# A change to a kernel

A Trainium2 kernel in raw Bass. Each change is traced through the code before it is run; then its result is given, and at the end why.

## The inputs

From the reference program:

~~~python
kernel_name = 'mk_gnn_resnorm_d2_gnn_r16_554ca6'
~~~

The reference program's inputs, by name, type and shape:

~~~text
x: float32 [6250, 256]
src: int32 [100000]
dst: int32 [100000]
edge_type_3: int32 [100000]
node_type_4: int32 [6250]
L0_gnn_W: float32 [256, 256]
L1_gnn_W_Q: float32 [3, 4, 8, 32, 32]
L1_gnn_W_K: float32 [3, 4, 8, 32, 32]
L1_gnn_W_V: float32 [3, 4, 8, 32, 32]
L1_gnn_W_E: float32 [3, 3, 8, 32, 32]
L1_gnn_mu: float32 [3, 8, 3]
L1_gnn_Wo: float32 [3, 256, 256]
L1_gnn_bo: float32 [3, 256]
L1_gnn_ln1_g: float32 [3, 256]
L1_gnn_ln1_b: float32 [3, 256]
L1_gnn_ln2_g: float32 [3, 256]
L1_gnn_ln2_b: float32 [3, 256]
L1_gnn_w1: float32 [3, 256, 1024]
L1_gnn_b1: float32 [3, 1024]
L1_gnn_w2: float32 [3, 1024, 256]
L1_gnn_b2: float32 [3, 256]
L1_gnn_out_g: float32 [256]
L1_gnn_out_b: float32 [256]
~~~

## The kernel

This version passes the check below. Parts that the changes do not touch are left out, as marked.

~~~python
import concourse.bass as bass
from concourse import mybir
from contextlib import ExitStack
F32 = mybir.dt.float32
I32 = mybir.dt.int32
BF16 = mybir.dt.bfloat16
U8 = mybir.dt.uint8
ALU = mybir.AluOpType
ACT = mybir.ActivationFunctionType
AX = mybir.AxisListType
PE_ENGINE = mybir.EngineType.PE
DVE_ENGINE = mybir.EngineType.DVE
ACT_ENGINE = mybir.EngineType.Activation
P = 128
N, E, D = 6250, 100000, 256
LAYERS, HEADS, HD = 3, 8, 32
NODE_TYPES, EDGE_TYPES = 4, 3
HIDDEN = 4 * D
WINDOWS = 50
# ... lines 20 to 23 left out
TILES = 16
DUOS = TILES // 2
NT = 832
BLOCKS = NT // TILES
PAIRS = NT // 2
RING = 16
# ... lines 30 to 33 left out
TURN_BANKS, IOTA_BANK = 2, 2
assert E // P + WINDOWS <= NT and N <= TYPE_STEP and NPAD < NOWHERE and NT % (2 * TILES) == 0 and TURNS % 2 == 0 and ROUNDS == TURNS
CHUNKS = -(-(NT + 1) // P)
# ... lines 37 to 42 left out
UROW = HEADS * UHEAD
# ... lines 44 to 48 left out
MARKS = CHUNKS * P // TILES
LOT = 8
LOT_DUOS = LOT // 2
# ... lines 52 to 60 left out
def need(eng, sem, value):
    if isinstance(value, int) and value <= 0:
        return
    eng.wait_ge(sem, value)
# ... lines 65 to 69 left out
def end_phase(nc, sems):
    engines = (nc.sync, nc.scalar, nc.vector, nc.tensor)
    for k, s in enumerate(sems):
# ... lines 73 to 85 left out
def reciprocal_sqrt(v, value, root, bits, half, done, count):
    at = [count]
    def then(inst):
        at[0] += 1
        inst.then_inc(done, 1)
        v.wait_ge(done, at[0])
# ... lines 92 to 99 left out
def constants(nc, g):
    with ExitStack() as ctx:
# ... lines 102 to 108 left out
        loaded = ctx.enter_context(nc.semaphore("const_loaded"))
        turned = ctx.enter_context(nc.semaphore("const_turned"))
        whole = N // P
        with nc.Block() as block:
# ... lines 113 to 120 left out
            def _(t):
                t.wait_ge(made, 6)
                t.wait_ge(masks, 3)
                t.transpose(g.ps[:, 0, 0:WINDOWS], type_rows_f[:], g.ident[0:WINDOWS, 0:WINDOWS]).then_inc(turned, 1)
            @block.gpsimd
            def _(pool):
                nc.gpsimd.memset(g.ident[:], 0.0).then_inc(made, 1)
# ... lines 128 to 131 left out
                nc.gpsimd.affine_select(out=g.tile_hot[:], in_=g.tile_hot[:], compare_op=ALU.is_ge, fill=0.0,
                                        base=0, pattern=[[-HEADS, TILES]], channel_multiplier=1).then_inc(made, 1)
# ... lines 134 to 138 left out
                nc.gpsimd.iota(diff[:], [[-1, P]], P, 1).then_inc(made, 1)
            @block.vector
            def _(v):
# ... lines 142 to 147 left out
                v.tensor_single_scalar(diff[:], diff[:], HEADS - 1, ALU.bitwise_and).then_inc(masks, 1)
                v.wait_ge(masks, 1)
                v.tensor_single_scalar(g.same_head[:], diff[:], 0, ALU.is_equal).then_inc(masks, 1)
                v.tensor_scalar(g.minus_ident[:], g.ident[:], -1.0, None, ALU.mult)
                v.tensor_copy(g.ident_b[:], g.ident[:])
# ... lines 153 to 157 left out
                for k in range(NODE_TYPES):
                    v.tensor_scalar(g.type_hot[:, :, k], type_col[:], float(k), None, ALU.is_equal)
        end_phase(nc, [made, masks, cleared, loaded, turned])
def index_tiles(nc, g):
    with ExitStack() as ctx:
        def sb(name, shape, dt=F32):
            return ctx.enter_context(nc.sbuf_tensor(name, shape, dt))
        def sem(name):
            s = ctx.enter_context(nc.semaphore(name))
            sems.append(s)
            return s
        sems = []
# ... lines 170 to 178 stand in the diff
        limit_col = sb("ix_limit_col", [P, 1])
        tile_iota = sb("ix_tile_iota", [P, CHUNKS])
        low = sb("ix_low", [P, CHUNKS, WINDOWS])
        first = sb("ix_first", [P, 1])
        probe = sb("ix_probe", [P, 1], I32)
        probed_rows = sb("ix_probed_rows", [P, P], I32)
# ... lines 185 to 187 left out
        end_col = sb("ix_end_col", [P, 1])
        end_diag = sb("ix_end_diag", [P, WINDOWS])
        work = sb("ix_work", [P, 12, WINDOWS])
        ints = sb("ix_ints", [P, WINDOWS], I32)
        mask = sb("ix_mask", [P, CHUNKS, WINDOWS])
# ... lines 193 to 199 stand in the diff
        listed = sb("ix_listed", [P, CHUNKS, 2 * P])
# ... lines 201 to 224 stand in the diff
        low_ready, low_counted, probe_ready, probed, end_ready, end_spread = (
            sem("ix_low_ready"), sem("ix_low_counted"), sem("ix_probe_ready"), g.probed, sem("ix_end_ready"),
            sem("ix_end_spread"))
        vec, base_ready, wdiag_ready, wrow_spread, wrow_copied = (
            sem("ix_vec"), sem("ix_base_ready"), sem("ix_wdiag_ready"), sem("ix_wrow_spread"), sem("ix_wrow_copied"))
# ... lines 230 to 244 stand in the diff
        tail = E // P - full * P
        rest = E % P
        with nc.Block() as block:
            @block.sync
            def _(sp):
                for a, src in enumerate((g.dst, g.src, g.edge_type)):
                    done = loaded if a == 0 else loaded_rest
                    sp.dma_start(raw[:, a, 0:full, :], src[0:full * P * P].rearrange("(c s e) -> s c e", c=full, s=P)).then_inc(done, 16)
                    if a == 0:
                        sp.wait_ge(cleared, 2)
                    sp.dma_start(raw[0:tail, a, full, :], src[full * P * P:E - rest].rearrange("(s e) -> s e", e=P)).then_inc(done, 16)
                    sp.dma_start(raw[tail:tail + 1, a, full, 0:rest], src[E - rest:E].rearrange("(s e) -> s e", s=1)).then_inc(done, 16)
                sp.wait_ge(loaded, 48)
                sp.dma_start(g.dst_d.rearrange("(c s) e -> s c e", s=P), raw[:, 0]).then_inc(rowed, 16)
                sp.wait_ge(packed, 1)
                sp.dma_start(g.pack_d[:, 0:P].rearrange("(c s) e -> s c e", s=P), pack[:]).then_inc(tabled, 16)
                sp.dma_start(g.pack_d[0:P - 1, P:2 * P], pack[1:P, 0, :]).then_inc(tabled, 16)
                sp.dma_start(g.pack_d[P - 1:(CHUNKS - 1) * P + P - 1, P:2 * P].rearrange("(c s) e -> s c e", s=P),
                             pack[:, 1:CHUNKS, :]).then_inc(tabled, 16)
# ... lines 264 to 275 left out
                sp.dma_start(g.key_d.rearrange("(c p) e -> p c e", p=P), key_row[:]).then_inc(stored, 16)
# ... lines 277 to 279 left out
            def _(pool):
                nc.gpsimd.iota(raw[:, 1, full, :], [[1, P]], 0, 0).then_inc(cleared, 1)
                nc.gpsimd.iota(limit_row[:], [[P, WINDOWS]], P, 0, allow_small_or_imprecise_dtypes=True)
                nc.gpsimd.iota(limit_col[:], [[0, 1]], P, P, allow_small_or_imprecise_dtypes=True)
                nc.gpsimd.iota(tile_iota[:], [[P, CHUNKS]], 0, 1, allow_small_or_imprecise_dtypes=True).then_inc(iotas, 1)
                pool.wait_ge(rowed, 16)
                pool.wait_ge(probe_ready, 1)
                nc.gpsimd.indirect_dma_start(probed_rows[:], None, g.dst_d, bass.IndirectOffsetOnAxis(probe[:], 0)).then_inc(probed, 16)
                pool.wait_ge(tabled, 48)
                pool.wait_ge(base_ready, 1)
# ... lines 290 to 296 stand in the diff
                    for j in range(2):
                        fetch_source(nc, g, n, j, g.idx_x[:, 2 * n + j:2 * n + j + 1])
            @block.tensor
            def _(t):
                t.wait_ge(low_ready, 1)
                for c in range(CHUNKS):
                    mm = t.matmul(ps[0:WINDOWS, 0, K_COL], low[:, c, :], g.ones[:, 0:1], start=c == 0, stop=c == CHUNKS - 1)
                mm.then_inc(low_counted, 1)
# ... lines 305 to 307 left out
                for c in range(CHUNKS):
                    mm = t.matmul(ps[:, 4 + c // 4, (c % 4) * P:(c % 4 + 1) * P], g.ones[:], wdiag[:, c, :], start=True, stop=True)
                mm.then_inc(wrow_spread, 1)
                for c in range(CHUNKS):
                    t.wait_ge(place_ready, c + 1)
# ... lines 313 to 341 stand in the diff
                    tr.then_inc(idx_turned, 1)
# ... lines 343 to 354 stand in the diff
                act.wait_ge(x_in, 16 * (-(-whole // (2 * CHUNK)) + 1))
                act.wait_ge(scales_ready, 1)
                for k in range(1, WINDOWS // CHUNK, 2):
                    for w in range(k * CHUNK, (k + 1) * CHUNK):
                        d = act.activation(x_rows[:, w, :], x_rows[:, w, :], ACT.Copy, scale=g.dis[:, w:w + 1])
                    d.then_inc(scaled_too, 1)
                act.wait_ge(idx_turned, 2)
                act.copy(g.idx_kv[:, 0:512], ps[:, 2, :])
                act.copy(g.idx_kv[:, 512:NT], ps[:, 3, 0:NT - 512])
            @block.vector
            def _(v):
                steps = [0]
                def then(inst):
                    steps[0] += 1
                    inst.then_inc(vec, 1)
                    v.wait_ge(vec, steps[0])
# ... lines 371 to 382 stand in the diff
                shape = [P, CHUNKS, WINDOWS]
                v.tensor_tensor(low[:], sample_f[:, :, None].to_broadcast(shape), limit_row[:, None, :].to_broadcast(shape),
                                ALU.is_lt).then_inc(low_ready, 1)
                v.tensor_single_scalar(low_bits[:], raw[:, 0], P - 1, ALU.bitwise_and)
                v.wait_ge(loaded_rest, 96)
                then(v.scalar_tensor_tensor(out=pack[:], in0=raw[:, 2], scalar=float(TYPE_STEP), in1=raw[:, 1], op0=ALU.mult, op1=ALU.add))
                v.scalar_tensor_tensor(out=pack[:], in0=pack[:], scalar=float(P), in1=low_bits[:], op0=ALU.mult, op1=ALU.add).then_inc(packed, 1)
# ... lines 390 to 396 left out
                then(v.scalar_tensor_tensor(out=end_col[:], in0=first[:], scalar=float(P), in1=count_col[:], op0=ALU.mult, op1=ALU.add))
                v.tensor_scalar(end_diag[:], g.ident[:, 0:WINDOWS], end_col[:], None, ALU.mult).then_inc(end_ready, 1)
# ... lines 399 to 421 left out
                v.tensor_single_scalar(base_row[:], base[:], 7, ALU.arith_shift_right).then_inc(base_ready, 1)
# ... lines 423 to 427 left out
                v.tensor_scalar(tv[:, WIN_P], tv[:, WIN], float(P), None, ALU.mult)
                then(v.tensor_scalar(tv[:, BEYOND], tile_iota[:], float(NT), None, ALU.is_ge))
                then(v.tensor_tensor(tv[:, WIN_NEXT], tv[:, WIN], tv[:, BEYOND], ALU.add))
                for c in range(CHUNKS):
                    d = v.tensor_scalar(wdiag[:, c, :], g.ident[:], tv[:, WIN_NEXT, c:c + 1], None, ALU.mult)
                d.then_inc(wdiag_ready, 1)
                for c in range(CHUNKS):
                    v.tensor_scalar(spare[:, c, :], g.iota[:], tv[:, LIVE, c:c + 1], float(4 * P), ALU.is_ge, ALU.mult)
                v.wait_ge(listed_in, 16 * CHUNKS)
                for k, shift in enumerate(SHIFTS):
                    width = P + shift - 1
                    then(v.copy_predicated(listed[:, :, 0:width], shift_bits[:, k, :, None].to_broadcast([P, CHUNKS, width]),
                                           listed[:, :, shift:shift + width]))
                then(v.tensor_copy(unpacked[:], listed[:, :, 0:P]))
                then(v.tensor_single_scalar(low_bits[:], unpacked[:], P - 1, ALU.bitwise_and))
                for c in range(CHUNKS):
                    v.tensor_tensor(place[:, c, :], low_bits[:, c, :], spare[:, c, :], ALU.add).then_inc(place_ready, 1)
# ... lines 445 to 476 stand in the diff
                then(v.tensor_scalar(work[:, SAFE], work[:, DEG], 1.0, None, ALU.max))
                reciprocal_sqrt(v, work[:, SAFE], work[:, ROOT], ints[:], work[:, HALF], vec, steps[0])
                steps[0] += RSQRT_SIGNALS
                v.scalar_tensor_tensor(out=g.dis[:], in0=work[:, DEG], scalar=0.0, in1=work[:, ROOT],
                                       op0=ALU.is_gt, op1=ALU.mult).then_inc(scales_ready, 1)
                v.wait_ge(scales_ready, 1)
                v.wait_ge(x_in, 16 * (-(-whole // (2 * CHUNK)) + 1))
                for k in range(0, WINDOWS // CHUNK, 2):
                    rows = x_rows[:, k * CHUNK:(k + 1) * CHUNK, :]
                    v.tensor_tensor(rows, rows, g.dis[:, k * CHUNK:(k + 1) * CHUNK, None].to_broadcast([P, CHUNK, D]),
                                    ALU.mult).then_inc(scaled, 1)
                then(v.tensor_tensor(spare[:], place[:], tv[:, WIN_P, :, None].to_broadcast([P, CHUNKS, P]), ALU.add))
                then(v.scalar_tensor_tensor(out=key_row[:], in0=spare[:], scalar=1.0, in1=valid[:], op0=ALU.add, op1=ALU.mult))
                v.tensor_scalar(key_row[:], key_row[:], -1.0, None, ALU.add).then_inc(key_row_ready, 1)
                v.memset(g.before[:, 0:1], 1.0)
                v.tensor_scalar(g.before[:, 1:BLOCKS], wrow[:, TILES - 1:NT - 1:TILES], -float(P), 1.0, ALU.mult, ALU.add)
                OWN, NEXT, LAST = range(3)
                def banks(of):
# ... lines 495 to 552 left out
                then(v.tensor_scalar(marks[:, START_W], marks[:, START_W], 1.0, None, ALU.add))
                then(v.scalar_tensor_tensor(out=marks[:, END_W], in0=marks[:, START_W], scalar=-float(ZERO_ROW),
                                            in1=marks[:, GOES_ON], op0=ALU.add, op1=ALU.mult))
                pairs = g.tab[0:1, 0:2 * BLOCKS].rearrange("p (b c) -> p b c", c=2)
                v.tensor_scalar(pairs[:, :, 0], marks[0:1, START_W, 0:BLOCKS], float(UROW), None, ALU.mult)
                v.tensor_scalar(pairs[:, :, 1], marks[0:1, END_W, 0:BLOCKS], float(ZERO_ROW), float(UROW), ALU.add, ALU.mult)
                first_bank = SUM_BANK * 512
                own, following, previous = bank_row[:, OWN], bank_row[:, NEXT], bank_row[:, LAST]
                banks(wrow[:])
# ... lines 562 to 565 left out
                then(v.memset(row_tmp[:], 0.0))
                banks(stretch)
                table(g.tab, LOTS, WORDS, 32, 0, 2 * LAG_Q, wrow, UROW, 2 * UROW)
                table(g.tab, LOTS, WORDS, 32, LOT, 2 * LAG_SUM, own, 512, first_bank)
                table(g.tab, LOTS, WORDS, 32, 2 * LOT, 2 * LAG_SUM, following, 512, first_bank)
# ... lines 571 to 577 stand in the diff
        bass.IndirectOffsetOnAxis(index, 0)).then_inc(g.landed[k], 16)
def gather_tiles(nc, pool, idx, used, fetch, first=0):
    for n in range(first, PAIRS):
        for sem in used:
            need_apart(pool, sem, n - RING + 1)
        for j in range(2):
            fetch(n % RING, j, idx[:, 2 * n + j:2 * n + j + 1])
GCN_EVAC = 3
BRING = 4
def gcn_edges(nc, g):
    with ExitStack() as ctx:
        def sb(name, shape, dt=F32):
            return ctx.enter_context(nc.sbuf_tensor(name, shape, dt))
        def sem(name):
            s = ctx.enter_context(nc.semaphore(name))
            sems.append(s)
            return s
        sems = []
        rows = g.gcn_rows
        hot = sb("gc_hot", [P, RING, 2, P])
# ... lines 598 to 619 left out
        with nc.Block() as block:
            @block.sync
            def _(sp):
                def load_keys(i):
                    for b in range(2):
                        tiles = g.key_d[bass.ds(2 * TILES * i + TILES * b, TILES), :]
                        sp.dma_start(kt[:, b, :], tiles[:, None, :].to_broadcast([TILES, HEADS, P])).then_inc(keys_in[b], 16)
# ... lines 627 to 634 left out
                def turn(i, last=False):
                    store_hots(i, 0)
                    need_apart(sp, rec_ready, i + 1)
                    sp.dma_start(g.rec_d[bass.ds(2 * i, 2)].rearrange("b p r -> p b r"), rec[:]).then_inc(stored, 16)
# ... lines 639 to 656 left out
            def _(act):
                def evacuate(n, j, words, w):
                    source, dest = flat[:, bass.ds(words[w], D)], g.sums[:, bass.ds(words[LOT + w], D)]
# ... lines 660 to 663 left out
                    act.copy(dest, source).then_inc(evacuated, 1)
                def turn(i, last=False):
                    for k in range(2 if last else RING):
# ... lines 667 to 672 left out
                        if not last:
# ... lines 674 to 678 left out
                            act.copy(hot_b[:, k % BRING], hot[:, k]).then_inc(hot_b_made, 1)
                            act.copy(hot8[:, b, u, :], hot[:, k].rearrange("p j n -> p (j n)")).then_inc(hot8_made, 1)
# ... lines 681 to 688 left out
            def _(t):
# ... lines 690 to 693 left out
                def turn(i):
                    for k in range(RING):
# ... lines 696 to 699 left out
                        at = [flat[:, bass.ds(words[2 * (k % LOT_DUOS) + j], D)] for j in range(2)]
# ... lines 701 to 705 left out
                        for j in range(2):
                            mm = t.matmul(g.ps[:, k % TURN_BANKS, j * P:(j + 1) * P], hot_b[:, k % BRING, j, :], g.ident_b[:],
                                          start=True, stop=True)
                        mm.then_inc(hot_b_turned, 1)
                        t.wait_ge(g.landed[k], 32 * i + 32)
                        for j in range(2):
                            mm = t.matmul(at[j], hot[:, k, j, :], rows[:, (2 * k + j) * D:(2 * k + j + 1) * D],
                                          start=False, stop=True, skip_group_check=True)
                            if j == 1:
                                mm.then_inc(summed, 1)
# ... lines 716 to 728 left out
            def _(v):
# ... lines 730 to 773 left out
                def make_hot(i, k):
                    n = RING * i + k
                    if k == 0:
                        need(v, hot_ready, n)
                        v.tensor_copy(place[:], g.minus_place[:, bass.ds(2 * RING * i, 2 * RING)]).then_inc(placed, 1)
# ... lines 779 to 781 left out
                    v.tensor_tensor(hot[:, k], minus_iota[:, None, :].to_broadcast([P, 2, P]),
                                    place[:, 2 * k:2 * k + 2, None].to_broadcast([P, 2, P]),
                                    ALU.is_equal).then_inc(hot_ready, 1)
                def copy_columns(i, k):
                    b, u = divmod(k, DUOS)
                    v.wait_ge(summed, RING * i + k + 1)
# ... lines 788 to 822 left out
def row_scales(v, s, rows, done, count):
# ... lines 824 to 827 left out
    of = slice(rows[0], rows[-1] + 1)
    v.wait_ge(done, count + 2)
    v.tensor_scalar(s.var[:, of], s.mom[:, of, 1], EPS, None, ALU.add).then_inc(done, 1)
# ... lines 831 to 885 left out
def gcn_nodes(nc, g):
    with ExitStack() as ctx:
        def sb(name, shape, dt=F32):
            return ctx.enter_context(nc.sbuf_tensor(name, shape, dt))
        def sem(name):
            s = ctx.enter_context(nc.semaphore(name))
            sems.append(s)
            return s
# ... lines 894 to 897 left out
        at = sb("gn_at", [P, 2, 2, 2, P])
# ... lines 899 to 901 left out
        scaled, turned, copied, mixed, added, vec, scales_ready, normed, normed_too, stored = (
            sem("gn_scaled"), sem("gn_turned"), sem("gn_copied"), sem("gn_mixed"), sem("gn_added"), sem("gn_vec"),
            sem("gn_scales_ready"), sem("gn_normed"), sem("gn_normed_too"), sem("gn_stored"))
        MIX_BANKS, PER_BATCH, LAG_NORM = 4, BATCH // 2, 7
        SHARED = STEPS - 3
        ps = g.ps
        pj = Projection(nc, g, 0, sb, sem, 6)
        pj.rows = lambda n, b: y[:, bass.ds(n, 1)].rearrange("p a c -> p (a c)")
        with nc.Block() as block:
            @block.sync
            def _(sp):
                sp.dma_start(w[:], g.gcn_w.rearrange("(c k) n -> k c n", c=2)).then_inc(w_in, 16)
                for k in range(BATCHES):
                    some = batch_of(k)
                    sp.dma_start(y[:, some[0]:some[-1] + 1], windows_in(g.x_d, some)).then_inc(x_in[k], 16)
                pj.load_weights(sp)
                for k in range(BATCHES):
                    some = batch_of(k)
# ... lines 920 to 922 left out
                    for dram in (g.x_d, g.x1_d):
                        sp.dma_start(windows_in(dram, some), y[:, some[0]:some[-1] + 1]).then_inc(stored, 16)
# ... lines 925 to 927 left out
            def _(t):
                def turn(n):
                    t.wait_ge(scaled, n + 1)
                    need(t, copied, n - 1)
                    for q in range(2 * windows_of(n)):
                        tr = t.transpose(ps[:, n % 2, q * P:(q + 1) * P], a[:, n % 2, q // 2, (q % 2) * P:(q % 2 + 1) * P],
                                         g.ident[:])
                    tr.then_inc(turned, 1)
                def mix(n):
                    t.wait_ge(copied, n + 1)
                    need(t, added, n - MIX_BANKS + 1)
                    for k in range(windows_of(n)):
                        for c in range(2):
                            mm = t.matmul(ps[:, 2 + n % MIX_BANKS, k * D:(k + 1) * D], at[:, n % 2, k, c, :], w[:, c, :],
                                          start=c == 0, stop=c == 1)
                    mm.then_inc(mixed, 1)
# ... lines 944 to 957 left out
            def _(act):
                def scale(n):
                    need(act, turned, n - 1)
                    for k, win in enumerate(step_of(n)):
                        d = act.activation(a[:, n % 2, k], g.sums[:, UROW * (win + 1):UROW * (win + 1) + D], ACT.Copy,
                                           scale=g.dis[:, win:win + 1])
                    d.then_inc(scaled, 1)
                def copy(n):
                    act.wait_ge(turned, n + 1)
                    need(act, mixed, n - 1)
                    width = 2 * windows_of(n) * P
                    act.copy(at[:, n % 2].rearrange("p w c n -> p (w c n)")[:, 0:width], ps[:, n % 2, 0:width]).then_inc(copied, 1)
                def normalize(n):
                    batch = n // PER_BATCH
                    act.wait_ge(scales_ready, batch + 1)
                    for win in step_of(n):
                        at_scale = win % BATCH
                        d = act.activation(y[:, win], y[:, win], ACT.Identity, bias=m.shift[:, batch % 2, at_scale:at_scale + 1],
                                           scale=m.rstd[:, batch % 2, at_scale:at_scale + 1])
# ... lines 977 to 1015 left out
            def _(v):
# ... lines 1017 to 1041 left out
                v.wait_ge(scales_ready, BATCHES)
# ... lines 1043 to 1051 left out
class Projection:
# ... lines 1053 to 1056 left out
        def sb(name, shape):
            return stage_sb(name + ("_next" if weight_bank == 3 else ""), shape)
# ... lines 1059 to 1077 left out
    def load_weights(self, sp):
        g, of = self.g, bass.ds(self.layer, 1)
        for t in range(NODE_TYPES):
            sp.dma_start(self.wk[t * HD:(t + 1) * HD, :, :], g.w_k[of, t].rearrange("a h d e -> (a d) h e")).then_inc(self.k_in, 16)
        sp.dma_start(self.we[:], g.w_e[of].rearrange("a t h m e -> (a m) t h e")).then_inc(self.k_in, 16)
        sp.dma_start(self.mu[:].rearrange("p h t -> p (h t)"),
                     g.mu[of].rearrange("a h t -> a (h t)").to_broadcast([P, HEADS * EDGE_TYPES])).then_inc(self.k_in, 16)
        for t in range(NODE_TYPES):
            rows = slice(t * HD, (t + 1) * HD)
            for dram, dest in ((g.w_q, self.w[rows, :, 0, :]), (g.w_v, self.w[rows, :, 1, :])):
                sp.dma_start(dest, dram[of, t].rearrange("a h d e -> (a d) h e")).then_inc(self.w_in, 16)
    def store_all(self, sp):
        g = self.g
        def store(i, both=True):
            for b in range(2 if both else 1):
                n = 2 * i + b
                sp.wait_ge(self.out_k, n + 1)
                rows = g.tab_d[:, bass.ds(P * n, P), :].rearrange("t p c -> p t c")
                sp.dma_start(rows[:, :, 0:D], self.ks[:, b].rearrange("p t h e -> p t (h e)")).then_inc(self.stored[b], 16)
# ... lines 1097 to 1105 left out
    def turn_weights(self, t):
        t.wait_ge(self.k_in, 16 * (NODE_TYPES + 2))
        for h in range(HEADS):
            tr = t.transpose(self.g.ps[0:HD, self.weight_bank + h // 4, (h % 4) * P:(h % 4 + 1) * P], self.wk[:, h, :], self.g.ident[:])
        tr.then_inc(self.kt_turned, 1)
    def mix_weights(self, t):
        t.wait_ge(self.kt_copied, 1)
        for h in range(HEADS):
            mm = t.matmul(self.g.ps[:, self.weight_bank + h // 4, (h % 4) * EDGE_TYPES * HD:(h % 4 + 1) * EDGE_TYPES * HD],
                          self.wkt[:, h, :], self.we[:, :, h, :], start=True, stop=True)
        mm.then_inc(self.w_mixed, 1)
    def turn(self, t, n, b):
        t.wait_ge(self.masked, n + 1)
        need(t, self.copied, n)
        for h in range(HEADS):
            tr = t.transpose(self.g.ps[:, h // 4, (h % 4) * P:(h % 4 + 1) * P],
                             self.xm[:, b, h].rearrange("p t d -> p (t d)"), self.g.ident[:])
        tr.then_inc(self.turned, 1)
    def mix(self, t, n, b):
# ... lines 1125 to 1127 left out
        for k, heads in enumerate(self.BANK_HEADS):
            for h in heads:
                mm = t.matmul(self.bank(b, k)[:, h - heads[0]], self.xmt[:, b, h, :], self.w[:, h], start=True, stop=True)
# ... lines 1131 to 1150 left out
    def copy(self, act, n, b):
        act.wait_ge(self.turned, n + 1)
        need(act, self.mixed, n - 1)
        act.copy(self.xmt[:, b].rearrange("p (k h) n -> p k (h n)", k=2), self.g.ps[:, 0:2, :]).then_inc(self.copied, 1)
# ... lines 1155 to 1205 left out
HRING = 4
WRING = 4
# ... lines 1208 to 1210 left out
class NodeWeights:
    def __init__(self, nc, ctx, tag):
        def sb(name, shape):
            return ctx.enter_context(nc.sbuf_tensor(name + tag, shape, F32))
# ... lines 1215 to 1218 left out
        self.rows = sb("nw_rows", [P, 6, D])
        self.loaded = ctx.enter_context(nc.semaphore("nw_loaded"))
def attention_edges(nc, g, layer, nw):
    with ExitStack() as ctx:
        def sb(name, shape, dt=F32):
            return ctx.enter_context(nc.sbuf_tensor(name + g.tag, shape, dt))
        def sem(name):
            s = ctx.enter_context(nc.semaphore(name))
            sems.append(s)
            return s
# ... lines 1229 to 1232 left out
        hot = sb("at_hot", [P, HRING, 2, P])
# ... lines 1234 to 1259 left out
        ps = g.ps
        flat = ps[:].rearrange("p b c -> p (b c)")
        SOFT_BANK, WEIGHT_BANK, Q_BANKS = 3, 2, 2
# ... lines 1263 to 1272 left out
        def steps(i, emit):
            for k in range(RING):
                def at(lag, k=k):
# ... lines 1276 to 1295 left out
        with nc.Block() as block:
# ... lines 1297 to 1340 left out
            def _(act):
                def evacuate(n, j, words, w, first_of_block=None):
                    source, dest = flat[:, bass.ds(words[w], UROW)], g.sums[:, bass.ds(words[LOT + w], UROW)]
# ... lines 1344 to 1391 left out
            def _(t):
# ... lines 1393 to 1396 left out
                def emit(k, at, i, words):
# ... lines 1398 to 1400 left out
                    if now := at(LAG_SUM):
# ... lines 1402 to 1408 left out
                        for j in range(2):
                            mm = t.matmul(own[j], hot[:, slot % HRING, j, :], wv[:, slot % WRING, j, :],
# ... lines 1411 to 1434 left out
                    if now := at(LAG_Q):
# ... lines 1436 to 1441 left out
                        for j in range(2):
                            mm = t.matmul(ps[:, slot % Q_BANKS, j * D:(j + 1) * D], hot_t[:, slot % HRING, j, :], q_rows[j],
# ... lines 1444 to 1570 left out
def attention_nodes(nc, g, layer, nw, following=None):
    with ExitStack() as ctx:
        def sb(name, shape, dt=F32):
            return ctx.enter_context(nc.sbuf_tensor(name + g.tag, shape, dt))
        def sem(name):
            s = ctx.enter_context(nc.semaphore(name))
            sems.append(s)
            return s
        sems = []
        wo, w1, w2, b1_row, rows, w_in = nw.wo, nw.w1, nw.w2, nw.b1_row, nw.rows, nw.loaded
# ... lines 1581 to 1583 left out
        some = sb("an_some", [P, 2, 2, HEADS])
        part = sb("an_part", [P, 2, 2, HEADS])
        a = sb("an_a", [P, 2, 2, D])
        at = sb("an_at", [P, 2, 2, P])
# ... lines 1588 to 1595 left out
        peeled, after = (4, 3) if last else (2, 2)
# ... lines 1597 to 1613 left out
        ps = g.ps
# ... lines 1615 to 1634 left out
        with nc.Block() as block:
# ... lines 1636 to 1672 left out
            def _(t):
# ... lines 1674 to 1676 left out
                def emit(n, b, i):
                    if real(n):
                        t.wait_ge(averaged, n + 1)
                        need(t, a_copied, n)
                        for q in range(2 * windows_of(n)):
                            tr = t.transpose(ps[:, 0, q * P:(q + 1) * P], a[:, b, q // 2, (q % 2) * P:(q % 2 + 1) * P], g.ident[:])
                        tr.then_inc(a_turned, 1)
                    if real(n - 2):
                        t.wait_ge(activated, HC * (n - 1) - 2)
                        need(t, vec2, CHAIN2 * (n - 3) + 1)
                        for w in range(windows_of(n - 2) if isinstance(n, int) else 2):
                            for c in range(HC):
                                if w == 0 and c == HC - 2:
                                    t.wait_ge(activated, HC * (n - 1))
                                mm = t.matmul(ps[:, 7, w * D:(w + 1) * D], ht[:, c, w * P:(w + 1) * P], w2[:, c, :],
                                              start=c == 0, stop=c == HC - 1)
                        mm.then_inc(fed, 1)
                    if real(n - 1):
# ... lines 1695 to 1697 left out
                        for c in range(2):
                            for w in range(wins):
                                q = 2 * c + w
                                tr = t.transpose(ps[:, 2, q * P:(q + 1) * P], x1[:, 1 - b, w, c * P:(c + 1) * P], g.ident[:])
                        tr.then_inc(x1_turned, 1)
                    if real(n):
                        t.wait_ge(a_copied, n + 1)
                        need(t, vec1, CHAIN1 * (n - 1) + 1)
                        for w in range(windows_of(n)):
                            for c in range(2):
                                mm = t.matmul(ps[:, 1, w * D:(w + 1) * D], at[:, w, c, :], wo[:, c, :], start=c == 0, stop=c == 1)
                        mm.then_inc(attended, 1)
                    if real(n - 1):
# ... lines 1711 to 1713 left out
                        for f in range(HC):
                            if f % 2 == 0:
                                need(t, activated, HC * (n - 2) + f + 2)
                            for c in range(2):
                                mm = t.matmul(ps[:, 3 + f // 2, (f % 2) * 2 * P:(f % 2 * 2 + wins) * P],
# ... lines 1719 to 1941 left out
        def sb(name, shape, dt=F32):
            return ctx.enter_context(nc.sbuf_tensor(name, shape, dt))
        g.ps = ctx.enter_context(nc.psum_tensor("ps", [P, 8, 512], F32))
        g.ident = sb("ident", [P, P])
        g.minus_ident = sb("minus_ident", [P, P])
        g.iota = sb("iota", [P, P])
# ... lines 1948 to 1961 left out
        with nc.sbuf_tensor("before", [P, BLOCKS], F32) as g.before, \
                nc.sbuf_tensor("minus_iota", [P, P], F32) as g.minus_iota, \
                nc.sbuf_tensor("minus_place", [P, CHUNKS * P], F32) as g.minus_place, \
# ... lines 1965 to 1996 left out
~~~

## The check

Each version is built for the chip and then run in the instruction-level simulator with its race detector on. The run must end, and the outputs must be finite and agree with the reference within bounds. A version can fail by a data race, a semaphore race, a deadlock, NaN or inf, wrong values, a read of memory that it has not written, or a refusal by the build. The simulator fills memory that was never written with NaN and refuses most reads of bytes that still belong to an earlier tile.

## Change 1, to the kernel above

~~~diff
--- before.py
+++ after.py
@@ -170,9 +170,13 @@
         lists = CHUNKS * P
         CHUNK = 5
         SHIFTS = (64, 32, 16, 8, 4, 2, 1)
-        HIST = 2 * TILES
+        HIGH, LOW = 32, 4
+        SETS = (range(0, 4), range(4, CHUNKS))
         raw = sb("ix_raw", [P, 3, CHUNKS, P], I32)
-        pack = sb("ix_pack", [P, CHUNKS, P])
+        MARK_WORDS = 9 * MARKS
+        room = sb("ix_room", [P, 7 * lists + MARK_WORDS])
+        pack, wdiag, kv_f, key_row = (room[:, k * lists:(k + 1) * lists].rearrange("p (c e) -> p c e", e=P) for k in range(4))
+        row_tmp = room[:, 4 * lists:5 * lists]
         low_bits = sb("ix_low_bits", [P, CHUNKS, P], I32)
         sample_f = sb("ix_sample_f", [P, CHUNKS])
         limit_row = sb("ix_limit_row", [P, WINDOWS])
@@ -193,7 +197,6 @@
         window_hot = sb("ix_window_hot", [P, CHUNKS, WINDOWS])
         tv = sb("ix_tile_values", [P, 8, CHUNKS])
         base = sb("ix_base", [P, CHUNKS], I32)
-        wdiag = sb("ix_wdiag", [P, CHUNKS, P])
         wrow = sb("ix_wrow", [P, CHUNKS * P])
         shift_bits = sb("ix_shift_bits", [P, len(SHIFTS), CHUNKS], I32)
         base_row = sb("ix_base_row", [P, CHUNKS], I32)
@@ -201,24 +204,22 @@
         unpacked = sb("ix_unpacked", [P, CHUNKS, P], I32)
         type_i = sb("ix_type_i", [P, CHUNKS, P], I32)
         src_f = sb("ix_src_f", [P, CHUNKS, P])
-        kv_f = sb("ix_kv_f", [P, CHUNKS, P])
         spare = sb("ix_spare", [P, CHUNKS, P])
         place = sb("ix_place", [P, CHUNKS, P])
         valid = sb("ix_valid", [P, CHUNKS, P])
-        key_row = sb("ix_key_row", [P, CHUNKS, P])
-        ones_b = sb("ix_ones_b", [P, 2], BF16)
-        hot = g.gcn_rows[:, 0:P * HIST].bitcast(BF16).rearrange("p (b n u) -> p b n u", b=2, n=P)
-        minus_nodes = g.gcn_rows[:, P * HIST:P * HIST * 3 // 2].bitcast(BF16).rearrange("p (n u) -> p n u", n=P)
-        minus_place_b = sb("ix_minus_place_b", [P, CHUNKS * P], BF16)
-        free = sb("ix_free", [P, 2 * CHUNKS * P + 9 * MARKS])
-        deg_cols = sb("ix_deg_cols", [P, CHUNKS * P])
-        deg_rows = g.gcn_rows[:, P * HIST * 3 // 2:P * HIST * 3 // 2 + CHUNKS * P]
+        part_b = sb("ix_part_b", [P, 2, lists], BF16)
+        place_i = raw[:].rearrange("p a c e -> p (a c e)")[:, 0:lists]
+        low_hot = raw[:].rearrange("p a c e -> p (a c e)")[:, lists:3 * lists].bitcast(BF16).rearrange("p (l t) -> p l t", l=LOW)
+        part_i = listed[:].rearrange("p c e -> p (c e)").bitcast(I32).rearrange("p (k t) -> p k t", k=2)
+        high_hots = (g.gcn_rows[:].bitcast(BF16).rearrange("p (c h s) -> p c h s", h=HIGH, s=P),
+                     room[:, 0:HIGH * 3 * P // 2].bitcast(BF16).rearrange("p (c h s) -> p c h s", h=HIGH, s=P))
+        counts = g.gcn_rows[:, 0:8 * P].rearrange("p (k l s) -> p k l s", k=2, l=LOW)
+        tile_degs = g.gcn_rows[:, 8 * P:16 * P].rearrange("p (k c h l) -> p k c h l", k=2, c=4, h=HIGH)
         row_int = low_bits[:].rearrange("p c e -> p (c e)")
         stretch, past = (listed[:].rearrange("p c e -> p (c e)")[:, k * lists:(k + 1) * lists] for k in range(2))
-        where = free[:, 0:2 * lists].rearrange("p (k t) -> p k t", k=2)
-        marks = free[:, 2 * lists:2 * lists + 9 * MARKS].rearrange("p (m b) -> p m b", m=9)
+        where = room[:, 5 * lists:7 * lists].rearrange("p (k t) -> p k t", k=2)
+        marks = room[:, 7 * lists:7 * lists + MARK_WORDS].rearrange("p (m b) -> p m b", m=9)
         bank_row = raw[:].rearrange("p a c e -> p a (c e)").bitcast(F32)
-        row_tmp = deg_cols
         cleared, iotas, loaded, loaded_rest, packed, tabled, rowed = (
             sem("ix_cleared"), sem("ix_iotas"), sem("ix_loaded"), sem("ix_loaded_rest"), sem("ix_packed"),
             sem("ix_tabled"), sem("ix_rowed"))
@@ -230,15 +231,29 @@
         listed_in, place_ready, place_turned, minus_ready, kv_ready, idx_turned = (
             g.listed_in, sem("ix_place_ready"), sem("ix_place_turned"), sem("ix_minus_ready"), sem("ix_kv_ready"),
             sem("ix_idx_turned"))
-        nodes_ready, hot_made, hot_used, degs_copied = (
-            sem("ix_nodes_ready"), sem("ix_hot_made"), sem("ix_hot_used"), sem("ix_degs_copied"))
-        deg_turned, deg_rows_ready, deg_ready, scales_ready = (
-            sem("ix_deg_turned"), sem("ix_deg_rows_ready"), sem("ix_deg_ready"), sem("ix_scales_ready"))
+        parted, low_made, high_made, counted, cut_out, cut_last = (
+            sem("ix_parted"), sem("ix_low_made"), sem("ix_high_made"), sem("ix_counted"), sem("ix_cut_out"),
+            sem("ix_cut_last"))
+        deg_turned, deg_rows_ready, deg_rows_last, deg_ready, scales_ready = (
+            sem("ix_deg_turned"), sem("ix_deg_rows_ready"), sem("ix_deg_rows_last"), sem("ix_deg_ready"),
+            sem("ix_scales_ready"))
         xs_stored, idx_x_ready = sem("ix_xs_stored"), sem("ix_idx_x_ready")
         x_in, scaled, scaled_too, key_row_ready, stored = (
             sem("ix_x_in"), sem("ix_scaled"), sem("ix_scaled_too"), sem("ix_key_row_ready"), sem("ix_stored"))
         ps = g.ps
         K_COL, END_AT, DEG_AT = slice(0, 1), slice(64, 64 + WINDOWS), slice(128, 128 + WINDOWS)
+        SET_BANK, TURN_BANK = (4, 0), (4, 5)
+        def tile_counts(k, tile):
+            at = SET_BANK[k] * 512 + tile * 4 * LOW
+            return ps[:].rearrange("p b c -> p (b c)")[0:len(SETS[k]) * HIGH, at:at + len(SETS[k]) * LOW]
+        def own_counts(k, c):
+            rows = slice(c * HIGH, (c + 1) * HIGH)
+            banks = ps[rows, SET_BANK[k]:SET_BANK[k] + 4, :].rearrange("p b (s u) -> p (b s) u", u=4 * LOW)
+            return (counts[rows, k].rearrange("p l s -> p s l"), banks[:, :, c * LOW:(c + 1) * LOW])
+        def turned_counts(k):
+            many = len(SETS[k])
+            source = ps[:, TURN_BANK[k], :].rearrange("p (l c h) -> p l c h", l=LOW, c=4)[:, :, 0:many, :]
+            return tile_degs[:, k, 0:many].rearrange("p c h l -> p l (c h)"), source.rearrange("p l c h -> p l (c h)")
         x_rows = g.sums[:, 0:WINDOWS * D].rearrange("p (w c) -> p w c", c=D)
         whole = N // P
         full = E // P // P
@@ -290,7 +305,6 @@
                 for c in range(CHUNKS):
                     nc.gpsimd.indirect_dma_start(listed[:, c, :], None, g.pack_d[0:E // P + 1, :],
                                                  bass.IndirectOffsetOnAxis(base_row[:, c:c + 1], 0)).then_inc(listed_in, 16)
-                pool.wait_ge(hot_used, NT // HIST)
                 pool.wait_ge(idx_x_ready, 1)
                 pool.wait_ge(xs_stored, 16 * (WINDOWS // CHUNK))
                 for n in range(AHEAD):
@@ -313,29 +327,34 @@
                     tr = t.transpose(ps[:, 2 + c // 4, (c % 4) * P:(c % 4 + 1) * P], place[:, c, :], g.ident[:])
                     if c in (3, CHUNKS - 1):
                         tr.then_inc(place_turned, 1)
-                def histogram(r, b):
-                    t.wait_ge(hot_made, r + 1)
-                    need(t, degs_copied, r - 1)
-                    for u in range(HIST):
-                        mm = t.matmul(ps[:, (1, 6)[b], u:u + 1], hot[:, b, :, u], ones_b[:, 0:1], start=True, stop=True)
-                    mm.then_inc(hot_used, 1)
-                histogram(0, 0)
-                histogram(1, 1)
-                with t.Fori(1, NT // HIST // 2) as i:
-                    histogram(2 * i, 0)
-                    histogram(2 * i + 1, 1)
-                t.wait_ge(degs_copied, NT // HIST)
+                t.wait_ge(minus_ready, 4)
+                t.wait_ge(parted, 2)
                 t.wait_ge(wrow_copied, 1)
+                t.wait_ge(low_made, 1)
+                for k, some in enumerate(SETS):
+                    t.wait_ge(high_made, k + 1)
+                    chunks = slice(some[0], some[-1] + 1)
+                    highs = high_hots[k].rearrange("p c h s -> p (c h) s")
+                    lows = low_hot.rearrange("p l (c s) -> p c l s", s=P)[:, chunks]
+                    for tile in range(P):
+                        mm = t.matmul(tile_counts(k, tile), highs[:, :, tile], lows[:, :, :, tile], start=True, stop=True)
+                    mm.then_inc(counted, 1)
+                for k, some in enumerate(SETS):
+                    t.wait_ge(cut_out, (4, 6)[k])
+                    if k == 1:
+                        t.wait_ge(cut_last, 1)
+                    rows = len(some) * HIGH
+                    for low_part in range(LOW):
+                        tr = t.transpose(ps[:, TURN_BANK[k], low_part * P:low_part * P + rows],
+                                         counts[0:rows, k, low_part, :], g.ident[0:rows, 0:rows])
+                    tr.then_inc(deg_turned, 1)
+                t.wait_ge(deg_rows_ready, 1)
+                t.wait_ge(deg_rows_last, 1)
                 for c in range(CHUNKS):
-                    tr = t.transpose(ps[:, 4 + c // 4, (c % 4) * P:(c % 4 + 1) * P], deg_cols[:, c * P:(c + 1) * P], g.ident[:])
-                tr.then_inc(deg_turned, 1)
-                t.wait_ge(deg_rows_ready, 1)
-                for c in range(CHUNKS):
-                    mm = t.matmul(ps[:, 0, DEG_AT], deg_rows[:, c * P:(c + 1) * P], window_hot[:, c, :],
+                    mm = t.matmul(ps[:, 0, DEG_AT], tile_degs[:, c // 4, c % 4].rearrange("p h l -> p (h l)"), window_hot[:, c, :],
                                   start=c == 0, stop=c == CHUNKS - 1)
                 mm.then_inc(deg_ready, 1)
                 t.wait_ge(kv_ready, 1)
-                t.wait_ge(minus_ready, 4)
                 for rows, bank in ((src_f, 6), (kv_f, 2)):
                     for c in range(CHUNKS):
                         tr = t.transpose(ps[:, bank + c // 4, (c % 4) * P:(c % 4 + 1) * P], rows[:, c, :], g.ident[:])
@@ -343,12 +362,16 @@
             @block.scalar
             def _(act):
                 for k, (start, stop) in enumerate(((0, 512), (512, lists))):
-                    act.wait_ge(place_turned, k + 1)
-                    act.activation(minus_place_b[:, start:stop], ps[:, 2 + k, 0:stop - start], ACT.Copy, scale=-1.0).then_inc(minus_ready, 1)
-                    act.activation(g.minus_place[:, start:stop], ps[:, 2 + k, 0:stop - start], ACT.Copy, scale=-1.0).then_inc(minus_ready, 1)
+                    act.wait_ge(parted, k + 1)
+                    act.activation(g.minus_place[:, start:stop], ps[:, 2 + k, 0:stop - start], ACT.Copy, scale=-1.0).then_inc(minus_ready, 2)
+                act.wait_ge(counted, 1)
+                for c in range(4):
+                    act.copy(*own_counts(0, c)).then_inc(cut_out, 1)
+                act.wait_ge(counted, 2)
+                for c in range(2):
+                    act.copy(*own_counts(1, c)).then_inc(cut_out, 1)
                 act.wait_ge(deg_turned, 1)
-                act.copy(deg_rows[:, 0:512], ps[:, 4, :])
-                act.copy(deg_rows[:, 512:lists], ps[:, 5, 0:lists - 512]).then_inc(deg_rows_ready, 1)
+                act.copy(*turned_counts(0)).then_inc(deg_rows_ready, 1)
                 act.wait_ge(idx_turned, 1)
                 act.copy(g.idx_x[:, 0:512], ps[:, 6, :])
                 act.copy(g.idx_x[:, 512:NT], ps[:, 7, 0:NT - 512]).then_inc(idx_x_ready, 1)
@@ -371,12 +394,9 @@
                 v.memset(raw[:, 0, full, :], NOWHERE)
                 v.memset(raw[:, 2, full, :], 0).then_inc(cleared, 1)
                 v.memset(first[:], 0.0)
-                v.memset(ones_b[:], 1.0)
                 v.memset(g.tab[:], 0)
                 v.memset(g.gcn_tab[:], 0)
-                v.memset(deg_cols[:], 0.0)
                 v.tensor_scalar(g.minus_iota[:], g.iota[:], -1.0, None, ALU.mult)
-                v.tensor_scalar(minus_nodes, g.iota[:, :, None].to_broadcast([P, P, HIST]), -1.0, None, ALU.mult).then_inc(nodes_ready, 1)
                 v.wait_ge(iotas, 1)
                 v.wait_ge(loaded, 48)
                 then(v.tensor_copy(sample_f[:], raw[:, 0, :, 0]))
@@ -445,32 +465,34 @@
                 v.wait_ge(wrow_spread, 1)
                 v.tensor_copy(wrow[:], ps[:, 4:6, :].rearrange("p b c -> p (b c)")[:, 0:lists]).then_inc(wrow_copied, 1)
                 v.wait_ge(wrow_copied, 1)
-                def hots(r, b):
-                    need(v, hot_used, r - 1)
-                    tiles = minus_place_b[:, bass.ds(HIST * r, HIST)]
-                    v.tensor_tensor(hot[:, b], tiles[:, None, :].to_broadcast([P, P, HIST]), minus_nodes,
-                                    ALU.is_equal).then_inc(hot_made, 1)
-                def degs(r, b):
-                    v.wait_ge(hot_used, r + 1)
-                    v.tensor_copy(deg_cols[:, bass.ds(HIST * r, HIST)], ps[:, (1, 6)[b], 0:HIST]).then_inc(degs_copied, 1)
-                v.wait_ge(minus_ready, 4)
-                v.wait_ge(nodes_ready, 1)
-                hots(0, 0)
-                hots(1, 1)
-                degs(0, 0)
-                with v.Fori(1, NT // HIST // 2) as i:
-                    hots(2 * i, 0)
-                    degs(2 * i - 1, 1)
-                    hots(2 * i + 1, 1)
-                    degs(2 * i, 0)
-                degs(NT // HIST - 1, 1)
+                for k, (start, stop) in enumerate(((0, 512), (512, lists))):
+                    v.wait_ge(place_turned, k + 1)
+                    v.tensor_copy(place_i[:, start:stop], ps[:, 2 + k, 0:stop - start]).then_inc(parted, 1)
+                v.wait_ge(parted, 2)
+                v.tensor_single_scalar(part_i[:, 0], place_i, LOW - 1, ALU.bitwise_and).then_inc(parted, 1)
+                v.tensor_single_scalar(part_i[:, 1], place_i, LOW.bit_length() - 1, ALU.arith_shift_right).then_inc(parted, 1)
+                v.wait_ge(parted, 4)
+                v.tensor_copy(part_b[:], part_i).then_inc(parted, 1)
+                v.wait_ge(parted, 5)
+                for low_part in range(LOW):
+                    d = v.tensor_single_scalar(low_hot[:, low_part], part_b[:, 0], float(low_part), ALU.is_equal)
+                d.then_inc(low_made, 1)
+                for k, some in enumerate(SETS):
+                    of = slice(some[0] * P, (some[-1] + 1) * P)
+                    for high in range(HIGH):
+                        d = v.tensor_single_scalar(high_hots[k][:, :, high], part_b[:, 1, of].rearrange("p (c s) -> p c s", s=P), float(high), ALU.is_equal)
+                    d.then_inc(high_made, 1)
                 v.tensor_scalar(valid[:], place[:], float(P), None, ALU.is_lt)
                 then(v.tensor_single_scalar(unpacked[:], unpacked[:], 7, ALU.arith_shift_right))
                 v.tensor_single_scalar(type_i[:], unpacked[:], TYPE_STEP.bit_length() - 1, ALU.arith_shift_right)
                 then(v.tensor_single_scalar(low_bits[:], unpacked[:], TYPE_STEP - 1, ALU.bitwise_and))
                 then(v.tensor_copy(src_f[:], low_bits[:]))
+                v.wait_ge(counted, 2)
+                v.tensor_copy(*own_counts(1, 2)).then_inc(cut_last, 1)
                 v.scalar_tensor_tensor(out=kv_f[:], in0=type_i[:], scalar=float(FILLED * P), in1=src_f[:], op0=ALU.mult,
                                        op1=ALU.add).then_inc(kv_ready, 1)
+                v.wait_ge(deg_turned, 2)
+                v.tensor_copy(*turned_counts(1)).then_inc(deg_rows_last, 1)
                 DEG, SAFE, ROOT, HALF = 7, 8, 9, 10
                 v.wait_ge(deg_ready, 1)
                 then(v.tensor_copy(work[:, DEG], ps[:, 0, DEG_AT]))
@@ -571,7 +593,7 @@
                 table(g.tab, LOTS, WORDS, 64, 0, LAG_EVAC, previous, 512, first_bank)
                 table(g.tab, LOTS, WORDS, 64, LOT, LAG_EVAC, where[:, 0], UROW, UNREAD_ROW * UROW)
         end_phase(nc, sems)
-AHEAD = 10
+AHEAD = RING
 def fetch_source(nc, g, k, j, index):
     nc.gpsimd.indirect_dma_start(
         g.gcn_rows[:, (2 * k + j) * D:(2 * k + j + 1) * D], None, g.xs_d,
~~~

### Trace

1. Hunks in order.
- Allocation: `pack`, `wdiag`, `kv_f`, `key_row`, `row_tmp`, `where`, `marks` become views of one tensor `room`. `HIST` gives way to `HIGH, LOW = 32, 4` and `SETS`.
- New views: `place_i` and `low_hot` in `raw`, `part_i` in `listed`, `high_hots` in `g.gcn_rows` and `room`, `counts` and `tile_degs` in `g.gcn_rows`; new tensor `part_b`.
- New semaphores `parted`, `low_made`, `high_made`, `counted`, `cut_out`, `cut_last`, `deg_rows_last`.
- Helpers `tile_counts`, `own_counts`, `turned_counts`; `SET_BANK = (4, 0)`, `TURN_BANK = (4, 5)`.
- Pool loses `wait_ge(hot_used, ...)`.
- Tensor: 2×128 count matmuls, 2×4 transposes, degree matmul from `tile_degs`; the `minus_ready` wait moves up.
- Scalar: one activation per half, six `own_counts` copies, one `turned_counts` copy.
- Vector: memsets of `ones_b` and `deg_cols` go; one-hot building; two PSUM copies.
- `AHEAD = RING`.

2. Shapes. CHUNKS = ceil(833/128) = 7 and lists = 896. `high_hots[0]` spans all of `g.gcn_rows`; `rows[:, (2*k+j)*D:...]` with RING 16 needs 32×256 = 8192 words, which is 16384 bf16 = 4×32×128, so c = 4. `high_hots[1]` is 6144 words, c = 3, covering `room` words 0 to 6143: the 7 lists end at 6272, so it overlaps every list up to `where`, and not `marks`. `low_hot` is 1792 words = 4×896 bf16. `part_i` is 2×896 of `listed`'s 1792 words. All divide evenly. The SBUF total cannot be formed; `room` drops five lists, `free`, `minus_place_b` and adds seven lists plus `part_b`, so it does not grow.

3. Count matmul footprint. Set 0: tile 0 writes flat columns 2048 to 2063, tile 127 writes 4080 to 4095, banks 4 to 7, 128 partitions. Set 1: banks 0 to 3, 96 partitions, 12 of each 16 columns. No output crosses a bank. Each has `start=True, stop=True`, which clears bits and not data, so neighbours survive. Both operands are bf16 in SBUF, K = 128. `highs` merges (c h) at one step of 128 elements; `lows` has steps 128 and 896.

4. Are the banks free? Banks 4, 5: `t.wait_ge(wrow_copied, 1)`. Banks 2, 3: vector reads end at `parted` 2, scalar reads at `minus_ready` 4 (2 + 2), both awaited. Bank 0 was read on vector earlier; those reads precede the `then(...)` chain before `place_ready`, though the reading lines are left out.

5. Scalar against vector on banks 2, 3. Scalar reads bank 2 after `parted` 1 while vector reads bank 3; scalar reads bank 3 after `parted` 2. Different banks throughout. `parted` has one incrementing engine; vector waits at 2, 4, 5 fall where nothing later is issued, and the Trainium skill, PSUM page, gives the vector queue as strict FIFO. `minus_ready` 4 needs both activations.

6. Aliases written by vector. `place_i` and `low_hot` overwrite `raw`. The DMA from `raw[:, 0]` ended at `rowed` 16, awaited by pool before the gather that vector awaits through `listed_in`. `raw[:, 1:3]` was read for `pack`, closed by `then`. `part_i` overwrites `listed` after `then(v.tensor_copy(unpacked[:], listed...))`. `high_hots[1]` overwrites `pack`: three stores give `tabled` 48, pool waits on it, then `listed_in` 112. It overwrites `wdiag`: `v.wait_ge(wrow_spread, 1)` precedes.

7. Later writes into `room`. `kv_f` is written after `v.wait_ge(counted, 2)`, so the set 1 matmuls no longer read it; `key_row`, `row_tmp`, `where` come later still on vector. `bank_row` reuses `raw` after the same wait. The removed memset of `deg_cols`: `row_tmp` is used in left-out lines 495 to 552 before the printed `memset(row_tmp)`; those lines are not visible. The bytes were written by `high_hots[1]`, so they are not unwritten.

8. `counts` overwrites `high_hots[0]`. Scalar writes `counts[:, 0]` after `counted` 1, which fires on the last set 0 matmul; the Trainium skill, TensorE page, states that matmuls complete in program order. Set 1 reads `room` and `raw` only. Scalar reads banks 4 to 7 while the tensor engine writes 0 to 3: disjoint.

9. After `counted` 2. Scalar reads banks 0 to 3 on partitions 0 to 63, vector on 64 to 95 (`own_counts(1, 2)`), with no order. Is that a collision? The Trainium skill, PSUM page, reports different quadrants of one bank running clean; these are quadrants 0, 1 against 2. The SBUF destinations differ by partition too.

10. Transposes. Set 0 writes bank 4 after `cut_out` 4, the four scalar reads of banks 4 to 7. Set 1 writes bank 5 after `cut_out` 6 and `cut_last` 1, reading rows 0 to 95, all written. Scalar then reads bank 4 while bank 5 is written; vector reads bank 5 after `deg_turned` 2. `counts` is words 0 to 1023, `tile_degs` 1024 to 2047; disjoint. For set 1 the source step l = 128 with (c h) merged to 96 written columns; the destination merges (c h) at step 4 (c step 128 = 32×4), l step 1.

11. Values. place = 4·high + low for place under 128. Spare entries carry +512, high ≥ 128, matching no `high` in 0 to 31; such values stay at least 128 in bf16. Column c·128+s of the turned places is tile c·128+s, so the diagonal block c counts edges per (high, low). `tile_degs[s, k, c]` flattened (h l) is node 4h+l, as `deg_rows` held. Tiles from 832 up now get computed counts where zeros stood; what they add depends on `window_hot` and `LIVE`, set in left-out lines.

12. Degree matmul and index transposes. Bank 0 is written after `deg_rows_ready` and `deg_rows_last`; the earlier `cut_out` 6 and `cut_last` waits freed banks 0 to 3. Banks 6, 7 were freed by `cut_out` 4, banks 2, 3 by the `cut_out` 6 and `cut_last` waits. `kv_ready` follows `then(src_f)`. Vector reads bank 0 while 6, 7, 2, 3 are written.

13. Pool with `AHEAD = RING` overwrites all of `g.gcn_rows`. `idx_x_ready` follows `idx_turned` 1, whose transposes come after the degree matmuls that last read `tile_degs`; these followed every write to `counts` and `tile_degs`. That replaces the removed `hot_used` wait. The use of `AHEAD` in `gcn_edges` is left out; `gather_tiles(first=...)` would start at n = 16 with need 1.

14. Deadlock? Vector issues `high_made` 2 before waiting on `counted` 2; `cut_last` and `kv_ready` precede its `deg_turned` 2 wait; scalar's `cut_out` 6 precedes its `deg_turned` wait. No cycle.

15. No printed line shows a fault. The riskiest new access is the unordered pair of reads of banks 0 to 3 in step 9, closed by `rows = slice(c * HIGH, (c + 1) * HIGH)`, which keeps them in separate quadrants. Next come the `room` aliases, closed by `v.wait_ge(counted, 2)`. The version should pass, with residual risk in left-out users of `row_tmp` and in the detector's bank granularity.

Verdict before the run: it passes the check (chance of passing: 62 in 100).

### Result

The version passed the check. It also gave the right result on a Trainium2 chip.

## Why change 1 passed

A near version failed with a data race:

~~~text
PsumBankConflict: PSUM bank conflict (core 0): DVE READ(ps) and the earlier Activation READ(ps) both use PSUM bank 2, partitions 0-31, and nothing orders them: the earlier instruction is Activation instruction #1 and engine DVE is only synchronized with Activation instructions through #0.
Prior Instruction I-644 : ACT Activation out=[dt.float32@minus_place_set:[[896, 128], [1, 512]]] in=[dt.float32@ps_set+1024:[[4096, 128], [1, 512]], 0, -1, 0] func=ActivationFunctionType.Copy  update:S[ix_minus_ready]+=2
[cut]
~~~

From that version to this one:

~~~diff
--- before.py
+++ after.py
@@ -363,5 +363,5 @@
             def _(act):
                 for k, (start, stop) in enumerate(((0, 512), (512, lists))):
-                    act.wait_ge(place_turned, k + 1)
+                    act.wait_ge(parted, k + 1)
                     act.activation(g.minus_place[:, start:stop], ps[:, 2 + k, 0:stop - start], ACT.Copy, scale=-1.0).then_inc(minus_ready, 2)
                 act.wait_ge(counted, 1)
~~~

The change adds a second reader of PSUM banks 2 and 3. The vector engine copies `ps[:, 2 + k, 0:stop - start]` into `place_i`, and the scalar engine reads the same region into `g.minus_place`, both on all 128 partitions. The rule comes from the Trainium skill, PSUM page: two engines on one bank and quadrant at once collide, reads against reads included, and colliding readers mostly get wrong data. The message agrees.

The line that keeps it right is `act.wait_ge(parted, k + 1)`. The vector copy of bank 2 raises `parted` to 1 on completion, so the scalar read of bank 2 follows it and can overlap only the vector read of bank 3. The scalar read of bank 3 follows `parted` 2.

The near version had `act.wait_ge(place_turned, k + 1)`, the same condition as `v.wait_ge(place_turned, k + 1)`, so both engines were released onto bank 2 together. The message names I-644, the activation into `minus_place` from `ps_set+1024` (2 × 512, bank 2). The vector read is cut from the message; it is likely the copy into `place_i`. In the kernel before the change that wait was safe, because both printed readers stood on the scalar queue.

The other unordered pair, `own_counts` on banks 0 to 3, is split by quadrant: partitions 0 to 63 against 64 to 95.

The trace in hindsight. Step 5 decided it; steps 4, 6 to 10, 12 and 13 closed the other new accesses, though step 15 ranked step 9 as riskiest rather than banks 2 and 3.

Step 2 is false where it says "so it does not grow". `room` has as many words as the five dropped lists and `free` together, but `part_b` declares 3584 bytes a partition against 1792 for `minus_place_b` and 4 for `ones_b`, so the declared total grows by 1788 bytes a partition. Its "up to `where`" holds only if `where` is included: `where` is words 4480 to 6271, and `high_hots[1]` covers all but the last 128 of them.

Step 1's "two PSUM copies" on vector is also false: the change adds four, two into `place_i`, `own_counts(1, 2)` and `turned_counts(1)`.

Steps 4, 7, 11 and 13 rested on left-out lines. The correct outputs settle `row_tmp`, tiles from 832 up and `AHEAD` for these inputs, and the detector accepted separate quadrants of one bank.

To carry over. When a change gives a PSUM region a second reader on another engine, check that one reader waits on the other's completion or uses another bank or quadrant; both waiting on the producing transpose orders neither against the other.
